# Per-tile routing tables moved to one tile per partition, with a ones-matmul to spread them and a repacked scratch area

A Trainium2 kernel in raw Bass, reviewed for correctness before it was run.

## The reference

~~~python
import numpy as np
import jax
import jax.numpy as jnp
def _softmax(x, axis=-1):
    return jax.nn.softmax(x, axis=axis)
def _gelu(x):
    return jax.nn.gelu(x, approximate=True)
def _silu(x):
    return jax.nn.silu(x)
def _sigmoid(x):
    return jax.nn.sigmoid(x)
def _layernorm(x, axis=-1, eps=1e-05):
    m = jnp.mean(x, axis=axis, keepdims=True)
    v = jnp.var(x, axis=axis, keepdims=True)
    return (x - m) / jnp.sqrt(v + eps)
def _scatter_add(tgt, idx, src, axis=0):
    return tgt.at[idx].add(src)
def _segment_sum(src, seg, n):
    return jax.ops.segment_sum(src, seg, n)
kernel_name = 'mk_adaln_ffn_d2_seqx_r4_a8d78d'
def setup_inputs(seed: int=0):
    np.random.seed(seed)
    _w = jnp.asarray
    def _rec_inputs():
        import jax
        import jax.numpy as jnp
        _rk = jax.random.key(seed)
        x = -7.109e-05 + 0.9999 * jax.random.normal(jax.random.fold_in(_rk, 1), (8, 512, 256), jnp.float32)
        _lenS = 512 - jax.random.randint(jax.random.fold_in(_rk, 7), (8,), 0, max(1, 512 // 4) + 1, jnp.int32)
        _lenS2 = 512 - jax.random.randint(jax.random.fold_in(_rk, 8), (8,), 0, max(1, 512 // 4) + 1, jnp.int32)
        itok_B_0_3 = jax.random.randint(jax.random.fold_in(_rk, 11), (8,), 0, 4, jnp.int32)
        itok_B_0_8 = jax.random.randint(jax.random.fold_in(_rk, 12), (8,), 0, 9, jnp.int32)
        return (x, itok_B_0_3, itok_B_0_8)
    x, itok_B_0_3, itok_B_0_8 = _rec_inputs()
    def _L0_cond_setup():
        import jax, jax.numpy as jnp
        import numpy as np
        D = 256
        RANK = 16
        ALPHA = 16.0
        SCALING = ALPHA / RANK
        N_LANG = 4
        B, S = (32, 512)
        key = jax.random.key(seed)
        k1, k2, k3, k4, k5 = jax.random.split(key, 5)
        x = jax.random.normal(k1, (B, S, D), dtype=jnp.float32)
        language_ids = jax.random.randint(k2, (B,), 0, N_LANG, dtype=jnp.int32)
        lora_A = jax.random.normal(k3, (N_LANG, RANK, D), dtype=jnp.float32) * 0.02
        lora_B = jax.random.normal(k4, (N_LANG, D, RANK), dtype=jnp.float32) * 0.02
        lang_embed = jax.random.normal(k5, (N_LANG, D), dtype=jnp.float32) * 0.02
        return {'x': x, 'language_ids': language_ids, 'lora_A': lora_A, 'lora_B': lora_B, 'lang_embed': lang_embed}
    _L0_cond_all = _L0_cond_setup()
    _L0_cond_in = {k: v for k, v in _L0_cond_all.items() if k in ('lora_A', 'lora_B', 'lang_embed')}
    del _L0_cond_all
    def _L0_ffn_setup():
        import jax, jax.numpy as jnp
        import numpy as np
        QMAX = 127.0
        def _ste_round(v):
            return v + jax.lax.stop_gradient(jnp.round(v) - v)
        def _act_fake_quant(x, clip_factor):
            scale = jax.nn.sigmoid(clip_factor) * jnp.max(jnp.abs(x)) / QMAX
            return jnp.clip(_ste_round(x / scale), -QMAX - 1.0, QMAX) * scale
        def _weight_fake_quant(w):
            scale = jnp.max(jnp.abs(w), axis=1, keepdims=True) / QMAX
            return jnp.clip(_ste_round(w / scale), -QMAX - 1.0, QMAX) * scale
        key = jax.random.key(seed)
        k1, k2, k3, k4 = jax.random.split(key, 4)
        B, S, H, I = (8, 2048, 256, 704)
        return {'x': jax.random.normal(k1, (B, S, H), dtype=jnp.float32), 'clip_x': jnp.full((1,), 4.0, dtype=jnp.float32), 'clip_down': jnp.full((1,), 4.0, dtype=jnp.float32), 'w_gate': jax.random.normal(k2, (I, H), dtype=jnp.float32) * 0.02, 'w_up': jax.random.normal(k3, (I, H), dtype=jnp.float32) * 0.02, 'w_down': jax.random.normal(k4, (H, I), dtype=jnp.float32) * 0.02}
    _L0_ffn_all = _L0_ffn_setup()
    _L0_ffn_in = {k: v for k, v in _L0_ffn_all.items() if k in ('clip_x', 'clip_down', 'w_gate', 'w_up', 'w_down')}
    del _L0_ffn_all
    def _L1_cond_setup():
        import jax, jax.numpy as jnp
        import numpy as np
        LN_EPS = 1e-05
        key = jax.random.key(seed)
        ks = jax.random.split(key, 8)
        B, S, H, A, L = (32, 512, 256, 64, 10)
        return {'hidden_states': jax.random.normal(ks[0], (B, S, H), dtype=jnp.float32), 'language_ids': jax.random.randint(ks[1], (B,), 0, L, dtype=jnp.int64), 'W1': jax.random.normal(ks[2], (L, H, A), dtype=jnp.float32) * (1.0 / np.sqrt(H)), 'b1': jnp.zeros((L, A), dtype=jnp.float32), 'W2': jax.random.normal(ks[3], (L, A, H), dtype=jnp.float32) * (1.0 / np.sqrt(A)), 'b2': jnp.zeros((L, H), dtype=jnp.float32), 'gamma': jnp.ones((L, H), dtype=jnp.float32), 'beta': jnp.zeros((L, H), dtype=jnp.float32)}
    _L1_cond_all = _L1_cond_setup()
    _L1_cond_in = {k: v for k, v in _L1_cond_all.items() if k in ('W1', 'b1', 'W2', 'b2', 'gamma', 'beta')}
    del _L1_cond_all
    def _L1_ffn_setup():
        import jax, jax.numpy as jnp
        import numpy as np
        NUM_EXPERTS_TOTAL = 9
        TOP_K = 2
        key = jax.random.key(seed)
        k0, k1, k2, k3, k4 = jax.random.split(key, 5)
        B, S, H, I = (2, 512, 256, 704)
        E = NUM_EXPERTS_TOTAL
        x = jax.random.normal(k0, (B, S, H), dtype=jnp.float32)
        Wr = jax.random.normal(k1, (H, E), dtype=jnp.float32) * 0.02
        Wg = jax.random.normal(k2, (E, H, I), dtype=jnp.float32) * 0.02
        Wu = jax.random.normal(k3, (E, H, I), dtype=jnp.float32) * 0.02
        Wd = jax.random.normal(k4, (E, I, H), dtype=jnp.float32) * 0.02
        return {'x': x, 'Wr': Wr, 'Wg': Wg, 'Wu': Wu, 'Wd': Wd}
    _L1_ffn_all = _L1_ffn_setup()
    _L1_ffn_in = {k: v for k, v in _L1_ffn_all.items() if k in ('Wr', 'Wg', 'Wu', 'Wd')}
    del _L1_ffn_all
    return {'x': x, 'itok_B_0_3': itok_B_0_3, 'itok_B_0_8': itok_B_0_8, 'L0_cond_lora_A': _L0_cond_in['lora_A'], 'L0_cond_lora_B': _L0_cond_in['lora_B'], 'L0_cond_lang_embed': _L0_cond_in['lang_embed'], 'L0_ffn_clip_x': _L0_ffn_in['clip_x'], 'L0_ffn_clip_down': _L0_ffn_in['clip_down'], 'L0_ffn_w_gate': _L0_ffn_in['w_gate'], 'L0_ffn_w_up': _L0_ffn_in['w_up'], 'L0_ffn_w_down': _L0_ffn_in['w_down'], 'L1_cond_W1': _L1_cond_in['W1'], 'L1_cond_b1': _L1_cond_in['b1'], 'L1_cond_W2': _L1_cond_in['W2'], 'L1_cond_b2': _L1_cond_in['b2'], 'L1_cond_gamma': _L1_cond_in['gamma'], 'L1_cond_beta': _L1_cond_in['beta'], 'L1_ffn_Wr': _L1_ffn_in['Wr'], 'L1_ffn_Wg': _L1_ffn_in['Wg'], 'L1_ffn_Wu': _L1_ffn_in['Wu'], 'L1_ffn_Wd': _L1_ffn_in['Wd']}
def reference(x, itok_B_0_3, itok_B_0_8, L0_cond_lora_A, L0_cond_lora_B, L0_cond_lang_embed, L0_ffn_clip_x, L0_ffn_clip_down, L0_ffn_w_gate, L0_ffn_w_up, L0_ffn_w_down, L1_cond_W1, L1_cond_b1, L1_cond_W2, L1_cond_b2, L1_cond_gamma, L1_cond_beta, L1_ffn_Wr, L1_ffn_Wg, L1_ffn_Wu, L1_ffn_Wd):
    import jax
    import jax.numpy as jnp
    def _L0_cond_ref(x, language_ids, lora_A, lora_B, lang_embed):
        import jax, jax.numpy as jnp
        import numpy as np
        D = 256
        RANK = 16
        ALPHA = 16.0
        SCALING = ALPHA / RANK
        N_LANG = 4
        B, S = (32, 512)
        A = lora_A[language_ids]
        Bm = lora_B[language_ids]
        emb = lang_embed[language_ids]
        t = jnp.einsum('bsd,brd->bsr', x, A)
        lora_out = jnp.einsum('bsr,bdr->bsd', t, Bm) * SCALING
        return lora_out + emb[:, None, :]
    def _L0_ffn_ref(x, clip_x, clip_down, w_gate, w_up, w_down):
        import jax, jax.numpy as jnp
        import numpy as np
        QMAX = 127.0
        def _ste_round(v):
            return v + jax.lax.stop_gradient(jnp.round(v) - v)
        def _act_fake_quant(x, clip_factor):
            scale = jax.nn.sigmoid(clip_factor) * jnp.max(jnp.abs(x)) / QMAX
            return jnp.clip(_ste_round(x / scale), -QMAX - 1.0, QMAX) * scale
        def _weight_fake_quant(w):
            scale = jnp.max(jnp.abs(w), axis=1, keepdims=True) / QMAX
            return jnp.clip(_ste_round(w / scale), -QMAX - 1.0, QMAX) * scale
        xq = _act_fake_quant(x, clip_x[0])
        gate = jnp.einsum('bsh,ih->bsi', xq, _weight_fake_quant(w_gate))
        up = jnp.einsum('bsh,ih->bsi', xq, _weight_fake_quant(w_up))
        h = _act_fake_quant(jax.nn.silu(gate) * up, clip_down[0])
        return jnp.einsum('bsi,hi->bsh', h, _weight_fake_quant(w_down))
    def _L1_cond_ref(hidden_states, language_ids, W1, b1, W2, b2, gamma, beta):
        import jax, jax.numpy as jnp
        import numpy as np
        LN_EPS = 1e-05
        w1 = W1[language_ids]
        w2 = W2[language_ids]
        h = jnp.einsum('bsh,bha->bsa', hidden_states, w1) + b1[language_ids][:, None, :]
        h = jax.nn.relu(h)
        adapted = jnp.einsum('bsa,bah->bsh', h, w2) + b2[language_ids][:, None, :]
        x = hidden_states + adapted
        mean = jnp.mean(x, axis=-1, keepdims=True)
        var = jnp.mean(jnp.square(x - mean), axis=-1, keepdims=True)
        normed = (x - mean) * jax.lax.rsqrt(var + LN_EPS)
        return normed * gamma[language_ids][:, None, :] + beta[language_ids][:, None, :]
    def _L1_ffn_ref(x, Wr, Wg, Wu, Wd):
        import jax, jax.numpy as jnp
        import numpy as np
        NUM_EXPERTS_TOTAL = 9
        TOP_K = 2
        B, S, H = x.shape
        E = NUM_EXPERTS_TOTAL
        T = B * S
        logits = jnp.einsum('bsh,he->bse', x, Wr)
        probs = jax.nn.softmax(logits, axis=-1)
        topk_w, topk_idx = jax.lax.top_k(probs, TOP_K)
        topk_w = topk_w / jnp.sum(topk_w, axis=-1, keepdims=True)
        xf = x.reshape(T, H)
        wf = topk_w.reshape(T, TOP_K)
        idxf = topk_idx.reshape(T, TOP_K)
        cw = jnp.zeros((T, E), dtype=x.dtype).at[jnp.arange(T)[:, None], idxf].add(wf)
        gate = jax.nn.silu(jnp.einsum('th,ehi->tei', xf, Wg))
        hidden = gate * jnp.einsum('th,ehi->tei', xf, Wu)
        out = jnp.einsum('tei,eih,te->th', hidden, Wd, cw)
        return out.reshape(B, S, H)
    x = x + _L0_ffn_ref(_L0_cond_ref(x, itok_B_0_3, L0_cond_lora_A, L0_cond_lora_B, L0_cond_lang_embed), L0_ffn_clip_x, L0_ffn_clip_down, L0_ffn_w_gate, L0_ffn_w_up, L0_ffn_w_down)
    x = x + _L1_ffn_ref(_L1_cond_ref(x, itok_B_0_8, L1_cond_W1, L1_cond_b1, L1_cond_W2, L1_cond_b2, L1_cond_gamma, L1_cond_beta), L1_ffn_Wr, L1_ffn_Wg, L1_ffn_Wu, L1_ffn_Wd)
    return x
_drawn_inputs = setup_inputs
def setup_inputs(seed=0):
    import zlib
    import numpy as np
    out = dict(_drawn_inputs(seed))
    spreads = {'L1_cond_b1': (0.0, 2.0),
     'L1_cond_b2': (0.0, 2.0),
     'L1_cond_gamma': (1.0, 0.6),
     'L1_cond_beta': (0.0, 2.0)}
    factors = {'L0_cond_lora_A': 8.0,
     'L0_cond_lora_B': 8.0,
     'L0_cond_lang_embed': 8.0,
     'L0_ffn_w_gate': 8.0,
     'L0_ffn_w_up': 8.0,
     'L0_ffn_w_down': 8.0,
     'L1_cond_W1': 27.208,
     'L1_cond_W2': 24.544,
     'L1_ffn_Wr': 23.944,
     'L1_ffn_Wg': 21.336,
     'L1_ffn_Wu': 8.0,
     'L1_ffn_Wd': 8.0}
    for name, (base, spread) in spreads.items():
        noise = np.random.default_rng([zlib.crc32(name.encode()), seed]).standard_normal(out[name].shape)
        drawn = base * np.exp(spread * noise) if base else spread * noise
        out[name] = jnp.asarray(drawn.astype(out[name].dtype))
    for name, factor in factors.items():
        out[name] = (out[name] * factor).astype(out[name].dtype)
    return out
~~~

## The kernel before

This version passed the check below.

Parts that the change does not touch are left out, as marked.

~~~python
from contextlib import ExitStack
import concourse.bass as bass
from concourse import mybir
P = 128
T = 4096
H = 256
I = 704
NB = 8
E = 9
REG = T + P
TILES = T * 2 // P + E - 1
DUMMY = E * REG
ROWS = DUMMY + P
PAY = 260
EC = E + 1
EW = 4 * I + 6 * H
MAGIC = 12582912.0
ALU = mybir.AluOpType
ACT = mybir.ActivationFunctionType
F32 = mybir.dt.float32
BF16 = mybir.dt.bfloat16
I32 = mybir.dt.int32
F16 = mybir.dt.float16
AX = mybir.AxisListType.X
AXY = mybir.AxisListType.XY
RMAX = bass.bass_isa.ReduceOp.max
CW = [P] * 5 + [I - 5 * P]
PW = [2 * I, 2 * I, 6 * H]
EXPO = 0x7F800000
SLOT = 6 * H
SOLO = 5
AHEAD = 6
def build_program(nc, xT, id0, id1, loraA, loraB, emb, clips, wg, wu, wd, W1, b1, W2, b2, gam, bet,
                  LT, Wr, Wg, Wu, Wd, out):
    ctx = ExitStack()
    with ctx:
        Xs = nc.dram_tensor("rows", (ROWS, PAY), F32, kind="Internal").ap()
        big = ctx.enter_context(nc.sbuf_tensor("big", [P, E * EW], F32))
        small = ctx.enter_context(nc.sbuf_tensor("small", [P, 14000], F32))
        ps = ctx.enter_context(nc.psum_tensor("ps", [P, 8, 512], F32))
# ... lines 41 to 61 left out
        onesf = carve(small, a, [P])
        identb = carve(small, a, [P], BF16)
        tri = carve(small, a, [P], BF16)
        onesb = carve(small, a, [P], BF16)
        D4 = carve(small, a, [4, E])
        RB = carve(small, a, [E])
        base = carve(small, a, [E])
        mhalf = carve(small, a, [2])
        negm = carve(small, a, [1])
        pcol = carve(small, a, [1])
        first_silu = carve(small, a, [2])
        io72 = carve(small, a, [TILES])
        offI = carve(small, a, [TILES], I32)
        rowI = carve(small, a, [TILES], I32)
        turnI = carve(small, a, [TILES], I32)
        rowF = carve(small, a, [TILES])
        slotF = carve(small, a, [TILES])
        ids = carve(small, a, [16], I32)
        cl = carve(small, a, [2])
        sig = carve(small, a, [2])
        sc = carve(small, a, [16])
        swg = carve(small, a, [3, 6])
        rwg = carve(small, a, [3, 6])
        cs = carve(small, a, [2, 6])
        mx = carve(small, a, [NB])
        hmx = carve(small, a, [NB * 3])
        SD = carve(small, a, [2])
        wd_at = a[0]
        wdT = carve(small, a, [6, H], BF16)
        WrS = carve(small, a, [2, E])
        padT = carve(small, a, [PAY])
# ... lines 93 to 110 left out
        AT = carve(small, a, [NB, 32])
        BT = carve(big, [1400], [NB, H])
# ... lines 113 to 147 left out
        OH = carve(small, a, [2, 36], BF16)
        posI = [carve(small, a, [2, 4], I32) for _ in range(4)]
        cmp9, hot9 = [carve(small, a, [E, E]) for _ in range(2)]
        a[0] = max(a[0], stages_end)
        xk = carve(small, a, [2, 512])
        TG = carve(small, a, [NB, P + 2 * EC])
        bWr = carve(small, a, [NB * E])
        W2G = carve(small, a, [NB * EC])
        eps2 = carve(small, a, [2])
        gb = carve(small, a, [2, 32])
        assert a[0] <= 14000, a
        al = [32768]
        LTs = carve(big, al, [NB, 134])
        al = [0]
        GT, BW = [carve(big, al, [NB, 2, E]) for _ in range(2)]
        a = [common]
        ag = [common]
        hTE = [carve(small, ag, [11, P], F16) for _ in range(2)]
        GE = carve(small, a, [TILES, E])
        GA = carve(small, a, [TILES, E])
        tt9 = [carve(small, a, [E]) for _ in range(7)]
        t72 = [carve(small, a, [TILES]) for _ in range(3)]
        srt9 = carve(small, a, [E, E])
        one_of = carve(small, a, [TILES, E])
        u_at = a[0]
        U = [carve(small, a, [TILES]) for _ in range(3)]
        assert a[0] <= pay_at
        xs = [carve(small, a, [PAY]) for _ in range(5)]
        xh = [carve(small, a, [2, H], F16) for _ in range(2)]
        xsT = [carve(small, a, [4, P], F16) for _ in range(2)]
        hid = [carve(small, a, [I]) for _ in range(2)]
        hh = [carve(small, a, [2 * I], F16) for _ in range(2)] + [carve(small, [wd_at], [2 * I], F16)]
        yw = [carve(small, a, [H]) for _ in range(3)]
        wt = [carve(small, a, [4]) for _ in range(9)]
        tok = [carve(small, a, [1], I32) for _ in range(9)]
        hc = [carve(small, a, [4]) for _ in range(4)]
        a[0] += -a[0] % 8
# ... lines 185 to 198 left out
        assert eb[0] <= 7 * EW + 1536
        def early(first, later):
            return lambda t: (first if t < SOLO else later)[t % len(later)]
        hB = bigf[:, 0:8 * 3072].rearrange("p (b c n) -> p b c n", b=8, c=6)
        cT = bigf[:, 8 * 3072:8 * 3072 + 8192].rearrange("p (b c) -> p b c", b=8)
        stage = bigf[:, 8 * EW:8 * EW + 4352]
        stg = stage[:, 0:1536].rearrange("p (c n) -> p c n", c=6)
        stu = stage[:, 1536:3072].rearrange("p (c n) -> p c n", c=6)
        std = bigf[:, 32768:32768 + 1408].rearrange("p (c n) -> p c n", c=2)
        qg = stage[:, 3072:3072 + 768].bitcast(BF16).rearrange("p (c n) -> p c n", c=6)
        qd = stage[:, 0:704].bitcast(BF16).rearrange("p (c n) -> p c n", c=2)
        stage_bf = stage[:, 0:768].bitcast(BF16)
        names = ("const edge ids wg wu wr wd clip gb lt pad baseI par rgp xbp wt pt pc gu pd px hd ad rk htopp xp gate up dn "
                 "gt tT cT wev sig xm sil ub w2g hy hu x1 relu sq bsc ex w2s hsum hhi xhi sg ha hhi2 "
                 "wq mx rg sc cs xb xq prod prodp hmx dg one hq x1T yl vpe g rstd id aff lgt rt df oh place pos route "
                 "pm perm first tb rowI slotF offI turnI oneof U hsc lo xlo xsT hid hsc2 hlo2 yw wc w "
                 "pad0 pad1 add0 add1 xk0 xk1 xst0 xst1 xst2 par0 par1 par2 hT0 hT1 hT2 xs0 xs1 xs2 xs3 xs4 "
                 "hl0 hl1 hl2 hl3").split()
        names += [f"in{b}" for b in range(NB)] + [f"hp{n}" for n in range(AHEAD)]
        names += [f"sc{b}{t}" for b in range(4) for t in range(4)]
        S = {n: ctx.enter_context(nc.semaphore("s_" + n)) for n in names}
        class Once:
            def __init__(self, e):
                self.e, self.seen, self.n = e, {}, {}
            def wait_ge(self, name, value):
                if value > self.seen.get(name, 0):
                    self.seen[name] = value
                    self.e.wait_ge(S[name], value)
            def up(self, name):
                self.n[name] = self.n.get(name, 0) + 1
                return self.n[name]
        POOL_NEG, POOL_PAD, POOL_ID, POOL_IDH, POOL_TG = 6, 17, 18, 19, 22
        WQ = (11, 22, 29)
        KX, KH = 5, 10
        RG_GT, RG_ALL = 4, 7
        XB_SPREAD, XB_WS, XB_UN = 3, 8, 11
        EARLY = 2
# ... lines 236 to 255 left out
        load_at.update({SOLO: 1, SOLO + 1: 1})
        def pieces(t):
            return [n for n, at_ in begin.items() if at_ == t]
        def col(v, n):
# ... lines 260 to 282 left out
        def hB_of(s):
            return hB[:, s // 2, :, 256 * (s % 2):256 * (s % 2) + 256]
        def gate_cols(k):
            return TG[:, :, 0:EC] if k else TG[:, :, EC + P:]
        def per_batch(v):
            return v.rearrange("p (b n) -> p b n", b=NB)
        def bc(v):
            return v.rearrange("p (t a) -> p t a", a=1).to_broadcast([P, 4, E])
        def bc9(v, inner):
            return v.rearrange("p (a n) -> p a n", a=1).to_broadcast([P, E, E]) if inner else v.rearrange(
                "p (n a) -> p n a", a=1).to_broadcast([P, E, E])
        psb = [ps[:, 6 + k, :].bitcast(BF16) for k in range(2)]
        psx = ps[:, 4, :].bitcast(F16)
        oh1, oh2 = [ohF[:, 36 * k:36 * k + 36].rearrange("p (t n) -> p t n", t=4) for k in range(2)]
        posIf = [v.rearrange("p k t -> p (k t)") for v in posI]
        cnt, nt, cum, step9, one9, tmp, nts = tt9
        e72, r72, d72 = t72
        c72 = cum.rearrange("p (a n) -> p a n", a=1).to_broadcast([P, TILES, E])
        a72 = step9.rearrange("p (a n) -> p a n", a=1).to_broadcast([P, TILES, E])
        i72 = io72.rearrange("p (t a) -> p t a", a=1).to_broadcast([P, TILES, E])
        rest = slice(SOLO, TILES)
        xs_, xh_, xsT_, hid_, hh_, hTE_ = early(xse, xs), early(xhe, xh), early(xsTe, xsT), early(hide, hid), early(hhe, hh), early(hTEe, hTE)
        yw_, wt_, tok_, hc_of = early(yw_e, yw), early(wte, wt), early(toke, tok), early(hce, hc)
        ST = 16
        last = NB - 1
        block = ctx.enter_context(nc.Block())
        @block.sync
        def _(e):
            w = Once(e)
            def load_x(b):
                e.dma_start(xin[:, b], xT[:, :, 512 * b:512 * b + 512].rearrange("c p n -> p c n")).then_inc(S[f"in{b}"], 16)
            def load_lora(b):
                w.wait_ge("ids", 32)
                v = e.value_load(ids[0:1, b:b + 1], min_val=0, max_val=3)
                s = S[f"in{b}"]
# ... lines 318 to 359 left out
            def load_piece(n):
                k, j = divmod(n, 3)
                w.wait_ge("perm", 1)
                if n < AHEAD:
                    w.wait_ge("hq", hq_after(ST - 1))
                elif k < E - 1:
                    w.wait_ge("lo", n - 2 if n >= AHEAD + 3 else 0)
                else:
                    w.wait_ge("lo", n if j else 0)
                    wait_rows()
                if k not in ranked:
# ... lines 371 to 379 left out
            def load_rows(t):
                if t < SOLO:
                    w.wait_ge("first", 1)
                    w.wait_ge("hq", hq_after(ST - 1))
                    w.wait_ge("pd", ST)
# ... lines 385 to 387 left out
                else:
                    w.wait_ge("rowI", 1)
                    wait_rows()
                    if t >= SOLO + 5:
# ... lines 392 to 477 left out
        def _(e):
# ... lines 479 to 506 left out
            def rank(b):
                oh = OH[:, b % 2, :]
                w.wait_ge("oh", b + 1)
                w.wait_ge("pos", b)
                w.wait_ge("xb", XB_UN)
                for t in range(5):
# ... lines 513 to 560 left out
            def piece_top(n):
# ... lines 562 to 564 left out
                else:
                    w.wait_ge("hsc", sc_after(n - 1))
                if n == 3:
                    w.wait_ge("sq", ST)
                e.matmul(top(n), onesb, col(wsb, n), start=True, stop=True).then_inc(S["htopp"], 1)
            def turn_rows(t):
                w.wait_ge("xlo", t + 1)
                w.wait_ge("xhi", t + 1)
                w.wait_ge("const", POOL_IDH)
                w.wait_ge("xsT", t)
                w.wait_ge("sq", ST)
                for k in range(4):
                    m = e.transpose(psx[:, P * k:P * k + P], xh_(t)[:, k // 2, P * (k % 2):P * (k % 2) + P], identh)
                m.then_inc(S["xp"], 1)
            def converted(t, j):
                w.wait_ge("hhi", last_piece(t, j) + 1)
                w.wait_ge("lo", last_piece(t, j) + 1)
            def proj(t, j):
                if j == 0 and t >= SOLO:
                    w.wait_ge("offI", 1)
                    off[t] = e.value_load(offI[0:1, t:t + 1], min_val=0, max_val=(E - 1) * 2 * EW)
                w.wait_ge("xsT", t + 1)
                w.wait_ge(("sg", "hid")[j], t)
                if t == 0:
                    w.wait_ge("x1T", ST)
                    w.wait_ge("sq", ST - 1)
                    w.wait_ge("relu", ST)
                converted(t, j)
                o = off[t] if t >= SOLO else 0
                for h in range(2):
                    for n, (k, xp, wp) in enumerate([(k, *c) for k in range(2) for c in ((0, 0), (0, 1), (1, 0))]):
                        m = e.matmul(ps[:, 2 * j + h, 0:352], xsT_(t)[:, 2 * xp + k, :],
                                     bigh[:, bass.ds(o + wp * EW + (2 * j + k) * I + 352 * h, 352)], start=(n == 0), stop=(n == 5))
                m.then_inc(S[("gate", "up")[j]], 1)
            def down(t):
                w.wait_ge(f"hT{t % 3}", 16 * use(t, 3))
                w.wait_ge("yw", t)
                converted(t, 2)
                o = off[t] if t >= SOLO else 0
                terms = [(5, 0, 5), (5, 1, 5)] + [x for c in range(5) for x in ((c, 0, c), (c, 1, c), (6 + c, 0, c))]
                for n, (hc_, wp, c) in enumerate(terms):
                    m = e.matmul(ps[:, 7, 0:H], hTE_(t)[:, hc_, :], bigh[:, bass.ds(o + wp * EW + 4 * I + H * c, H)],
                                 start=(n == 0), stop=(n == len(terms) - 1))
                m.then_inc(S["dn"], 1)
            project(0)
            project(1)
            turn(0)
            expand(0)
            for i in range(2, NB + 1):
                if i < NB:
# ... lines 615 to 627 left out
            w.wait_ge("xb", XB_SPREAD)
            e.matmul(ps[:, 6, 256:336], onesf[0:80, :], spread[0:80, 0:80], start=True, stop=True).then_inc(S["xbp"], 1)
            w.wait_ge("edge", 2)
            w.wait_ge("rg", RG_ALL)
# ... lines 632 to 660 left out
                if i >= 5 and i % 2 == 1:
                    rank((i - 5) // 2)
            logits_and_rows(ST - 1)
            adapter_in(ST - 1)
            adapter_out(ST - 1)
            rank(6)
            piece_top(0)
            piece_top(1)
            turn_rows(0)
            proj(0, 0)
            piece_top(2)
            rank(last)
            for t in range(TILES + 3):
                if 0 < t < TILES:
                    proj(t, 0)
                for n in pieces(t - 1):
                    piece_top(n)
                if t + 1 < TILES:
                    turn_rows(t + 1)
                if t >= 3:
                    down(t - 3)
                if t < TILES:
                    proj(t, 1)
        @block.scalar
        def _(e):
            w = Once(e)
            def evac_t(b):
                w.wait_ge("pt", b + 1)
                w.wait_ge("pc", b - 1)
                e.activation(tT[0:16, b % 2, :], ps[0:16, b % 2, :], ACT.Copy).then_inc(S["tT"], 1)
            def evac_c(b):
# ... lines 692 to 751 left out
            def piece_sum(n):
# ... lines 753 to 755 left out
                if n >= 9:
                    w.wait_ge("lo", AHEAD)
                e.activation(halves_out(n)[0], slot_in(n), ACT.Square, accum_out=col(wsum, n)).then_inc(S["hsum"], 1)
                w.wait_ge("hsum", 2 * n + 1)
                e.activation(col(wsb, n), col(wsum, n), ACT.Copy).then_inc(S["hsum"], 1)
            def piece_hi(n):
                w.wait_ge("hsc", sc_after(n))
                e.activation(halves_out(n)[0], slot_in(n), ACT.Copy, scale=col(wsc, n)).then_inc(S["hhi"], 1)
            def x_hi(t):
# ... lines 765 to 767 left out
            def silu(t):
# ... lines 769 to 771 left out
                else:
                    w.wait_ge("hsc", sc_after(0) + 1)
                w.wait_ge("hlo2", t - 1)
                e.activation(hid_(t).rearrange("p (a n) -> p a n", a=2), ps[:, 0:2, 0:352], ACT.Silu, scale=factor(t, 0)).then_inc(S["sg"], 1)
            def h_bound(t):
                w.wait_ge("hid", t + 1)
                w.wait_ge(f"hT{t % 3}", 16 * (t // 3))
                w.wait_ge("w", t - 3)
                e.activation(hh_(t)[:, 0:I], hid_(t), ACT.Abs, accum_out=hc_of(t)[:, 0:1]).then_inc(S["ha"], 1)
            def h_hi(t):
                w.wait_ge("hsc2", 3 * t + 3)
                e.activation(hh_(t)[:, 0:I], hid_(t), ACT.Copy, scale=hc_of(t)[:, 2:3]).then_inc(S["hhi2"], 1)
            evac_t(0)
# ... lines 785 to 838 left out
            piece_sum(2)
            second_weight(last)
            piece_hi(2)
            w.wait_ge("ex", NB)
            e.activation(first_silu[:, 1:2], pcol, ACT.Silu)
            x_hi(1)
            for t in range(TILES + 1):
                if t >= 1:
                    h_bound(t - 1)
                if t + 2 < TILES:
                    x_hi(t + 2)
                if t >= 1:
                    h_hi(t - 1)
                if t < TILES:
                    silu(t)
                for n in pieces(t):
                    piece_sum(n)
                for n in pieces(t - 1):
                    piece_hi(n)
        @block.vector
        def _(e):
            w = Once(e)
            placed = {}
            def quantise_w(j):
                st, sem, n, qb = ((stg, "wg", 6, qg), (stu, "wu", 6, qg), (std, "wd", 2, qd))[j]
                w.wait_ge(sem, 16 if j == 2 else 32)
                w.wait_ge("edge", 4)
                e.tensor_reduce(swg[:, j, 0:n], st, AX, ALU.max, apply_absolute_value=True).then_inc(S["wq"], 1)
                w.wait_ge("wq", w.up("wq"))
                e.tensor_scalar(swg[:, j, 0:n], swg[:, j, 0:n], 1.0 / 127.0, None, ALU.mult).then_inc(S["wq"], 1)
                w.wait_ge("wq", w.up("wq"))
                e.reciprocal(rwg[:, j, 0:n], swg[:, j, 0:n]).then_inc(S["wq"], 1)
                w.wait_ge("wq", w.up("wq"))
                for c in range(n):
                    e.tensor_scalar(st[:, c, :], st[:, c, :], rwg[:, j, c:c + 1], MAGIC, ALU.mult, ALU.add).then_inc(S["wq"], 1)
                    m = w.up("wq")
                w.wait_ge("wq", m)
                e.tensor_scalar(st, st, MAGIC + 127.0, MAGIC - 128.0, ALU.min, ALU.max).then_inc(S["wq"], 1)
                w.wait_ge("wq", w.up("wq"))
                w.wait_ge("wt", j)
                e.tensor_scalar(qb, st, MAGIC, None, ALU.subtract).then_inc(S["wq"], 1)
                assert w.up("wq") == WQ[j]
            def largest_c(b):
                w.wait_ge("cT", b + 1)
                e.tensor_reduce(mx[:, b:b + 1], cT[:, b, :], AX, ALU.max, apply_absolute_value=True).then_inc(S["mx"], 1)
            def scale(at_, parts, n):
                e.tensor_reduce(sc[:, at_:at_ + 1], parts, AX, ALU.max).then_inc(S["sc"], 1)
                w.wait_ge("sc", w.up("sc"))
                w.wait_ge("const", POOL_ID)
                e.tensor_scalar(spread, ident, sc[:, at_:at_ + 1], None, ALU.mult).then_inc(S["sc"], 1)
                w.up("sc")
                w.wait_ge("par", n + 1)
                e.tensor_reduce(sc[:, at_ + 1:at_ + 2], ps[:, 7, 0:P], AX, ALU.max).then_inc(S["sc"], 1)
                w.wait_ge("sc", w.up("sc"))
                w.wait_ge("sig", 1)
# ... lines 894 to 897 left out
            def clip_x(b):
                w.wait_ge("xm", b + 1)
                w.wait_ge("gu", 6 * (b - 1))
                e.tensor_scalar(xq[:, b % 2, :], cT[:, b, :], MAGIC + 127.0, MAGIC, ALU.min, ALU.subtract).then_inc(S["xq"], 1)
                w.wait_ge("xq", 2 * b + 1)
                e.tensor_scalar(xq[:, b % 2, :], xq[:, b % 2, :], -128.0, None, ALU.max).then_inc(S["xq"], 1)
            def top_of_pair(p):
                w.wait_ge(*prod_after(2 * p))
                w.wait_ge(*prod_after(2 * p + 1))
                e.tensor_reduce(hmx[:, p:p + 1], hB[:, p // 3, 2 * (p % 3):2 * (p % 3) + 2], AXY, ALU.max,
                                apply_absolute_value=True).then_inc(S["hmx"], 1)
            def residual(s):
                w.wait_ge("pd", s + 1)
# ... lines 911 to 917 left out
            def clip_h(s):
                if s < EARLY:
                    w.wait_ge("hy", s + 1)
                    w.wait_ge("gu", 6 * NB)
                    e.tensor_scalar(hq[:, s % 2], hB_of(s), MAGIC + 127.0, MAGIC, ALU.min, ALU.subtract).then_inc(S["hq"], 1)
                    w.wait_ge("hq", 2 * s + 1)
                    e.tensor_scalar(hq[:, s % 2], hq[:, s % 2], -128.0, None, ALU.max).then_inc(S["hq"], 1)
                else:
                    w.wait_ge("hu", s - EARLY + 1)
                    e.tensor_scalar(hq[:, s % 2], hq[:, s % 2], 255.0, -128.0, ALU.min, ALU.add).then_inc(S["hq"], 1)
            def variance(s):
                r = s % 2
# ... lines 930 to 933 left out
            def positions(b):
# ... lines 935 to 937 left out
                e.tensor_tensor(pos, ps[:, 6, 128:164].rearrange("p (t n) -> p t n", t=4),
                                base.rearrange("p (a n) -> p a n", a=1).to_broadcast([P, 4, E]), ALU.add).then_inc(S["place"], 1)
                w.wait_ge("place", b + 1)
                e.tensor_tensor(base, ps[:, 6, 192:201], base, ALU.add).then_inc(S["pos"], 1)
            def gain(s):
                b, r = s // 2, s % 2
# ... lines 944 to 1003 left out
            def payload(b):
# ... lines 1005 to 1015 left out
                w.wait_ge("rt", m_poh)
                e.tensor_reduce(pk, poh.rearrange("p (a n) -> p a n", n=E), AX, ALU.add).then_inc(S["rt"], 1)
                m_pk = w.up("rt")
                w.wait_ge("rt", m_rws)
# ... lines 1020 to 1026 left out
            def order_experts():
                w.wait_ge("pos", 6)
                e.tensor_tensor(key, base, RB, ALU.subtract).then_inc(S["pm"], 1)
                w.wait_ge("pm", w.up("pm"))
                e.scalar_tensor_tensor(key, key, 16.0, D4[:, 0, :], ALU.mult, ALU.add).then_inc(S["pm"], 1)
                w.wait_ge("pm", w.up("pm"))
                e.tensor_tensor(cmp9, bc9(key, True), bc9(key, False), ALU.is_gt).then_inc(S["pm"], 1)
                w.wait_ge("pm", w.up("pm"))
                e.tensor_reduce(key, cmp9, AX, ALU.add).then_inc(S["pm"], 1)
                w.wait_ge("pm", w.up("pm"))
                e.tensor_tensor(hot9, bc9(key, True), bc9(io9, False), ALU.is_equal).then_inc(S["pm"], 1)
                w.wait_ge("pm", w.up("pm"))
                e.tensor_tensor(cmp9, hot9, bc9(io9, True), ALU.mult).then_inc(S["pm"], 1)
                w.wait_ge("pm", w.up("pm"))
                e.tensor_reduce(perm[:, 0:E], cmp9, AX, ALU.add).then_inc(S["pm"], 1)
                w.wait_ge("pm", w.up("pm"))
                e.tensor_copy(permI, perm[:, 0:E]).then_inc(S["perm"], 1)
            def first_tiles():
                e.tensor_scalar(row5, perm[:, 0:1], float(REG), None, ALU.mult).then_inc(S["pm"], 1)
                w.wait_ge("pm", w.up("pm"))
                e.tensor_scalar(rowF[:, 0:SOLO], io72[:, 0:SOLO], 128.0, row5, ALU.mult, ALU.add).then_inc(S["pm"], 1)
                w.wait_ge("pm", w.up("pm"))
                e.tensor_copy(rowI[:, 0:SOLO], rowF[:, 0:SOLO])
                e.tensor_scalar(slotF[:, 0:SOLO], rowF[:, 0:SOLO], pcol, None, ALU.add).then_inc(S["first"], 1)
            def piece_scale(n):
                un = col(wun, n)
                w.wait_ge("htopp", n + 1)
                e.tensor_scalar(un.bitcast(I32), top(n).bitcast(I32), 1, EXPO, ALU.logical_shift_right, ALU.bitwise_and).then_inc(S["hsc"], 1)
                w.wait_ge("hsc", w.up("hsc"))
                e.tensor_scalar(un, un, 2.0 ** -113, 2.0 ** 49, ALU.max, ALU.mult).then_inc(S["hsc"], 1)
                w.wait_ge("hsc", w.up("hsc"))
                e.reciprocal(col(wsc, n), un).then_inc(S["hsc"], 1)
                assert w.up("hsc") == sc_after(n)
                if n % 3 < 2:
                    e.tensor_scalar(col(wunx, n), un, xsc[:, 4:5], None, ALU.mult).then_inc(S["hsc"], 1)
                    w.up("hsc")
            def piece_lo(n, part):
# ... lines 1064 to 1068 left out
                if part[-1] == 1:
                    m.then_inc(S["lo"], 1)
            def unscale(n):
                k, j = divmod(n, 3)
                src = col(wun if j == 2 else wunx, n)
                t0 = -(-16 * k // 3)
                w.wait_ge("hsc", sc_after(n) + (j < 2))
                w.wait_ge("U", n - 2)
                w.wait_ge("oneof", 1)
                e.scalar_tensor_tensor(U[j][:, t0:TILES], one_of[:, t0:TILES, k], src, U[j][:, t0:TILES], ALU.mult, ALU.add).then_inc(S["U"], 1)
            def table_counts():
                e.tensor_tensor(cnt, base, RB, ALU.subtract).then_inc(S["tb"], 1)
                m = w.up("tb")
                e.memset(one9, 1.0).then_inc(S["tb"], 1)
                m_one = w.up("tb")
                w.wait_ge("tb", m)
                e.tensor_scalar(tmp, cnt, 1.0 / 128, 127.0 / 256, ALU.mult, ALU.add).then_inc(S["tb"], 1)
                w.wait_ge("tb", w.up("tb"))
                e.tensor_scalar(nt, tmp, MAGIC, MAGIC, ALU.add, ALU.subtract).then_inc(S["tb"], 1)
                m = w.up("tb")
                e.tensor_tensor(step9, perm[:, 1:E + 1], perm[:, 0:E], ALU.subtract).then_inc(S["tb"], 1)
                m_step = w.up("tb")
                w.wait_ge("tb", m)
                e.tensor_tensor(srt9, hot9, bc9(nt, True), ALU.mult).then_inc(S["tb"], 1)
                w.wait_ge("tb", w.up("tb"))
                e.tensor_reduce(nts, srt9, AX, ALU.add).then_inc(S["tb"], 1)
                m = w.up("tb")
                w.wait_ge("tb", m_step)
                e.tensor_scalar(step9, step9, float(REG), None, ALU.mult).then_inc(S["tb"], 1)
                m_step = w.up("tb")
                w.wait_ge("tb", m_step)
                e.scalar_tensor_tensor(step9, nts, -128.0, step9, ALU.mult, ALU.add).then_inc(S["tb"], 1)
                placed["step9"] = w.up("tb")
                e.tensor_tensor_scan(cum, one9, nts, 0.0, ALU.mult, ALU.add).then_inc(S["tb"], 1)
                placed["cum"] = w.up("tb")
            def table_rows():
                w.wait_ge("tb", placed["cum"])
                e.tensor_tensor(GE, i72, c72, ALU.is_ge).then_inc(S["tb"], 1)
                w.wait_ge("tb", w.up("tb"))
                w.wait_ge("tb", placed["step9"])
                e.tensor_tensor(GA, GE, a72, ALU.mult).then_inc(S["tb"], 1)
                w.wait_ge("tb", w.up("tb"))
                e.tensor_reduce(r72, GA, AX, ALU.add).then_inc(S["tb"], 1)
                w.wait_ge("tb", w.up("tb"))
                e.scalar_tensor_tensor(r72, io72, 128.0, r72, ALU.mult, ALU.add).then_inc(S["tb"], 1)
                w.wait_ge("tb", w.up("tb"))
                e.tensor_scalar(rowF[:, rest], r72[:, rest], row5, float(DUMMY), ALU.add, ALU.min).then_inc(S["tb"], 1)
                w.wait_ge("tb", w.up("tb"))
                e.tensor_copy(rowI[:, rest], rowF[:, rest]).then_inc(S["rowI"], 1)
                e.tensor_scalar(slotF[:, rest], rowF[:, rest], pcol, None, ALU.add).then_inc(S["slotF"], 1)
            def table_experts():
                e.tensor_reduce(e72, GE, AX, ALU.add).then_inc(S["tb"], 1)
                w.wait_ge("tb", w.up("tb"))
                e.tensor_scalar(d72[:, 0:1], e72[:, 0:1], float(E), None, ALU.is_equal)
                e.tensor_tensor(d72[:, 1:TILES], e72[:, 1:TILES], e72[:, 0:TILES - 1], ALU.subtract).then_inc(S["tb"], 1)
                w.wait_ge("tb", w.up("tb"))
                e.scalar_tensor_tensor(d72, e72, float(E), d72, ALU.is_equal, ALU.add).then_inc(S["tb"], 1)
                m = w.up("tb")
                w.wait_ge("tb", m)
                e.tensor_scalar(e72, e72, float(E - 1), float(2 * EW), ALU.min, ALU.mult).then_inc(S["tb"], 1)
                w.wait_ge("tb", w.up("tb"))
                e.tensor_copy(offI, e72).then_inc(S["offI"], 1)
                e.tensor_copy(turnI, d72).then_inc(S["turnI"], 1)
            def table_scales():
                e.tensor_scalar(one_of[:, :, 0:1], GE[:, :, 0:1], -1.0, 1.0, ALU.mult, ALU.add)
                e.tensor_tensor(one_of[:, :, 1:E - 1], GE[:, :, 0:E - 2], GE[:, :, 1:E - 1], ALU.subtract)
                e.tensor_copy(one_of[:, :, E - 1], GE[:, :, E - 2])
                e.memset(small[:, u_at:u_at + 3 * TILES], 0.0).then_inc(S["oneof"], 1)
                for n in range(3):
                    unscale(n)
            def x_lo(t):
                w.wait_ge("xhi", t + 1)
                w.wait_ge("xp", t - 1)
                e.tensor_tensor(xh_(t)[:, 1, :], xs_(t)[:, 0:H], xh_(t)[:, 0, :], ALU.subtract).then_inc(S["xlo"], 1)
            def evac_rows(t):
                w.wait_ge("xp", t + 1)
                w.wait_ge("up", t - 1)
                e.tensor_copy(xsT_(t), psx[:, 0:4 * P].rearrange("p (k n) -> p k n", k=4)).then_inc(S["xsT"], 1)
            def unscaled(t, j):
                if t >= SOLO:
                    w.wait_ge("U", last_piece(t, j) + 1)
                else:
                    w.wait_ge("hsc", sc_after(j) + (j < 2))
            def times(t):
                v = hid_(t).rearrange("p (a n) -> p a n", a=2)
                w.wait_ge("sg", t + 1)
                w.wait_ge("up", t + 1)
                unscaled(t, 1)
                e.scalar_tensor_tensor(v, ps[:, 2:4, 0:352], factor(t, 1), v, ALU.mult, ALU.mult).then_inc(S["hid"], 1)
            def h_scale(t):
                c = hc_of(t)
                w.wait_ge("ha", t + 1)
                w.wait_ge("w", t - 3)
                e.tensor_scalar(c[:, 1:2].bitcast(I32), c[:, 0:1].bitcast(I32), EXPO, None, ALU.bitwise_and).then_inc(S["hsc2"], 1)
                w.wait_ge("hsc2", 3 * t + 1)
                e.tensor_scalar(c[:, 1:2], c[:, 1:2], 2.0 ** -100, 2.0 ** -14, ALU.max, ALU.mult).then_inc(S["hsc2"], 1)
                w.wait_ge("hsc2", 3 * t + 2)
                e.reciprocal(c[:, 2:3], c[:, 1:2]).then_inc(S["hsc2"], 1)
            def h_lo(t):
                w.wait_ge("hhi2", t + 1)
                w.wait_ge(f"hT{t % 3}", 16 * (t // 3))
                for o, a_, b_ in ((I, 5 * P, I), (6 * P, 0, 5 * P)):
                    m = e.scalar_tensor_tensor(hh_(t)[:, o:o + b_ - a_], hid_(t)[:, a_:b_], hc_of(t)[:, 2:3], hh_(t)[:, a_:b_], ALU.mult, ALU.subtract)
                m.then_inc(S["hlo2"], 1)
            def finish(t):
                w.wait_ge("w", t + 1)
# ... lines 1175 to 1177 left out
                unscaled(t, 2)
                e.tensor_scalar(yw_(t), ps[:, 7, 0:H], wt_(t)[:, 3:4], factor(t, 2), ALU.mult, ALU.mult).then_inc(S["yw"], 1)
            for z in (wgT, wuT):
                e.memset(z[:, :, I:6 * P], 0.0).then_inc(S["edge"], 1)
# ... lines 1182 to 1194 left out
            for k in range(2):
                wr_ = WrS[:, k:k + 1, :].to_broadcast([P, NB, E])
                for to, at_ in ((GT, 130), (BW, 132)):
                    e.tensor_tensor(to[:, :, k, :], wr_, LTs[:, :, at_ + k:at_ + k + 1].to_broadcast([P, NB, E]), ALU.mult).then_inc(S["rg"], 1)
            w.wait_ge("mx", NB)
            scale(0, mx, 0)
            w.wait_ge("sc", KX)
            for j in range(2):
                e.tensor_scalar(cs[:, j, :], swg[:, j, :], sc[:, 0:1], None, ALU.mult).then_inc(S["cs"], 1)
            w.wait_ge("rgp", 1)
            e.tensor_copy(bWr, ps[:, 5, 0:NB * E]).then_inc(S["rg"], 1)
# ... lines 1206 to 1208 left out
            w.wait_ge("gb", 32)
            e.tensor_reduce(xsc[0:80, 0:2], gb[0:80], AX, ALU.max, apply_absolute_value=True).then_inc(S["xb"], 1)
            w.wait_ge("xb", w.up("xb"))
            e.scalar_tensor_tensor(xsc[0:80, 2:3], xsc[0:80, 0:1], 16.0, xsc[0:80, 1:2], ALU.mult, ALU.max).then_inc(S["xb"], 1)
            w.wait_ge("xb", w.up("xb"))
            e.tensor_scalar(spread[0:80, 0:80], ident[0:80, 0:80], xsc[0:80, 2:3], None, ALU.mult).then_inc(S["xb"], 1)
            assert w.up("xb") == XB_SPREAD
            clip_x(0)
            w.wait_ge("xbp", 1)
            e.tensor_reduce(xsc[:, 6:7], ps[:, 6, 256:336], AX, ALU.max).then_inc(S["xb"], 1)
            w.wait_ge("xb", w.up("xb"))
            e.tensor_scalar(xsc[:, 4:5].bitcast(I32), xsc[:, 6:7].bitcast(I32), EXPO, None, ALU.bitwise_and).then_inc(S["xb"], 1)
            w.wait_ge("xb", w.up("xb"))
            e.tensor_scalar(xsc[:, 4:5], xsc[:, 4:5], 2.0 ** -60, 2.0 ** -13, ALU.max, ALU.mult).then_inc(S["xb"], 1)
# ... lines 1223 to 1446 left out
def kernel(x, itok_B_0_3, itok_B_0_8, L0_cond_lora_A, L0_cond_lora_B, L0_cond_lang_embed, L0_ffn_clip_x,
# ... lines 1448 to 1488 left out
    for name, a in ins.items():
        a = np.ascontiguousarray(a)
        arrays["in_" + name] = a
        aps[name] = nc.dram_tensor("in_" + name, a.shape, mb.dt.from_np(a.dtype), kind="ExternalInput").ap()
    out = nc.dram_tensor("out_0", (4096 + 128, 256), mb.dt.float32, kind="ExternalOutput").ap()
# ... lines 1494 to 1498 left out
~~~

## The change

The tables that give each of the 72 expert tiles its first row, weight offset, expert turn and expert number were built as [72, 9] arrays repeated on every partition. The new code lets partition p compute the four numbers of tile p with [P, 9] and [P, 1] operations, places them on a diagonal, and has TensorE sum the diagonal against ones so that every partition gets all 72 values in PSUM bank 6. This removes the wide Vector passes over GE and GA, and the GE, GA and t72 buffers. ScalarE also converts finished weight pieces before it sums the next ones.

~~~diff
--- before.py
+++ after.py
@@ -73,9 +73,9 @@
         io72 = carve(small, a, [TILES])
         offI = carve(small, a, [TILES], I32)
         rowI = carve(small, a, [TILES], I32)
         turnI = carve(small, a, [TILES], I32)
-        rowF = carve(small, a, [TILES])
+        rowF = carve(small, a, [SOLO])
         slotF = carve(small, a, [TILES])
         ids = carve(small, a, [16], I32)
         cl = carve(small, a, [2])
         sig = carve(small, a, [2])
@@ -162,12 +162,12 @@
         GT, BW = [carve(big, al, [NB, 2, E]) for _ in range(2)]
         a = [common]
         ag = [common]
         hTE = [carve(small, ag, [11, P], F16) for _ in range(2)]
-        GE = carve(small, a, [TILES, E])
-        GA = carve(small, a, [TILES, E])
-        tt9 = [carve(small, a, [E]) for _ in range(7)]
-        t72 = [carve(small, a, [TILES]) for _ in range(3)]
+        tt9 = [carve(small, a, [E]) for _ in range(10)]
+        of_tile = carve(small, a, [4])
+        reached = carve(small, a, [4])
+        on_diagonal = carve(small, a, [4, TILES])
         srt9 = carve(small, a, [E, E])
         one_of = carve(small, a, [TILES, E])
         u_at = a[0]
         U = [carve(small, a, [TILES]) for _ in range(3)]
@@ -210,9 +210,9 @@
         stage_bf = stage[:, 0:768].bitcast(BF16)
         names = ("const edge ids wg wu wr wd clip gb lt pad baseI par rgp xbp wt pt pc gu pd px hd ad rk htopp xp gate up dn "
                  "gt tT cT wev sig xm sil ub w2g hy hu x1 relu sq bsc ex w2s hsum hhi xhi sg ha hhi2 "
                  "wq mx rg sc cs xb xq prod prodp hmx dg one hq x1T yl vpe g rstd id aff lgt rt df oh place pos route "
-                 "pm perm first tb rowI slotF offI turnI oneof U hsc lo xlo xsT hid hsc2 hlo2 yw wc w "
+                 "pm perm first tb otile tbp rowI slotF offI turnI oneof U hsc lo xlo xsT hid hsc2 hlo2 yw wc w "
                  "pad0 pad1 add0 add1 xk0 xk1 xst0 xst1 xst2 par0 par1 par2 hT0 hT1 hT2 xs0 xs1 xs2 xs3 xs4 "
                  "hl0 hl1 hl2 hl3").split()
         names += [f"in{b}" for b in range(NB)] + [f"hp{n}" for n in range(AHEAD)]
         names += [f"sc{b}{t}" for b in range(4) for t in range(4)]
@@ -294,13 +294,11 @@
         psb = [ps[:, 6 + k, :].bitcast(BF16) for k in range(2)]
         psx = ps[:, 4, :].bitcast(F16)
         oh1, oh2 = [ohF[:, 36 * k:36 * k + 36].rearrange("p (t n) -> p t n", t=4) for k in range(2)]
         posIf = [v.rearrange("p k t -> p (k t)") for v in posI]
-        cnt, nt, cum, step9, one9, tmp, nts = tt9
-        e72, r72, d72 = t72
-        c72 = cum.rearrange("p (a n) -> p a n", a=1).to_broadcast([P, TILES, E])
-        a72 = step9.rearrange("p (a n) -> p a n", a=1).to_broadcast([P, TILES, E])
-        i72 = io72.rearrange("p (t a) -> p t a", a=1).to_broadcast([P, TILES, E])
+        cnt, nt, cum, step9, one9, tmp, nts, at_or_past, past, way = tt9
+        eye72 = ident[:, 0:TILES].rearrange("p (a n) -> p a n", a=1).to_broadcast([P, 4, TILES])
+        ps_row, ps_off, ps_turn, ps_expert = [ps[:, 6, TILES * n:TILES * n + TILES] for n in range(4)]
         rest = slice(SOLO, TILES)
         xs_, xh_, xsT_, hid_, hh_, hTE_ = early(xse, xs), early(xhe, xh), early(xsTe, xsT), early(hide, hid), early(hhe, hh), early(hTEe, hTE)
         yw_, wt_, tok_, hc_of = early(yw_e, yw), early(wte, wt), early(toke, tok), early(hce, hc)
         ST = 16
@@ -595,8 +593,12 @@
                     for n, (k, xp, wp) in enumerate([(k, *c) for k in range(2) for c in ((0, 0), (0, 1), (1, 0))]):
                         m = e.matmul(ps[:, 2 * j + h, 0:352], xsT_(t)[:, 2 * xp + k, :],
                                      bigh[:, bass.ds(o + wp * EW + (2 * j + k) * I + 352 * h, 352)], start=(n == 0), stop=(n == 5))
                 m.then_inc(S[("gate", "up")[j]], 1)
+            def tables():
+                w.wait_ge("otile", 1)
+                w.wait_ge("pos", NB)
+                e.matmul(ps[:, 6, 0:4 * TILES], onesf, on_diagonal.rearrange("p a n -> p (a n)"), start=True, stop=True).then_inc(S["tbp"], 1)
             def down(t):
                 w.wait_ge(f"hT{t % 3}", 16 * use(t, 3))
                 w.wait_ge("yw", t)
                 converted(t, 2)
@@ -672,8 +674,10 @@
             rank(last)
             for t in range(TILES + 3):
                 if 0 < t < TILES:
                     proj(t, 0)
+                if t == 1:
+                    tables()
                 for n in pieces(t - 1):
                     piece_top(n)
                 if t + 1 < TILES:
                     turn_rows(t + 1)
@@ -850,12 +854,12 @@
                 if t >= 1:
                     h_hi(t - 1)
                 if t < TILES:
                     silu(t)
+                for n in pieces(t - 1):
+                    piece_hi(n)
                 for n in pieces(t):
                     piece_sum(n)
-                for n in pieces(t - 1):
-                    piece_hi(n)
         @block.vector
         def _(e):
             w = Once(e)
             placed = {}
@@ -1100,40 +1104,51 @@
                 e.scalar_tensor_tensor(step9, nts, -128.0, step9, ALU.mult, ALU.add).then_inc(S["tb"], 1)
                 placed["step9"] = w.up("tb")
                 e.tensor_tensor_scan(cum, one9, nts, 0.0, ALU.mult, ALU.add).then_inc(S["tb"], 1)
                 placed["cum"] = w.up("tb")
+                w.wait_ge("tb", placed["cum"])
+                e.tensor_scalar(at_or_past, cum, pcol, None, ALU.is_le).then_inc(S["tb"], 1)
+                m_at = w.up("tb")
+                e.tensor_scalar(past, cum, pcol, None, ALU.is_lt).then_inc(S["tb"], 1)
+                m_past = w.up("tb")
+                w.wait_ge("tb", m_at)
+                w.wait_ge("tb", placed["step9"])
+                e.tensor_tensor(way, at_or_past, step9, ALU.mult).then_inc(S["tb"], 1)
+                m_way = w.up("tb")
+                e.tensor_reduce(of_tile[:, 3:4], at_or_past, AX, ALU.add).then_inc(S["tb"], 1)
+                m_e = w.up("tb")
+                w.wait_ge("tb", m_past)
+                e.tensor_reduce(reached[:, 0:1], past, AX, ALU.add).then_inc(S["tb"], 1)
+                m_p = w.up("tb")
+                w.wait_ge("tb", m_way)
+                e.tensor_reduce(reached[:, 1:2], way, AX, ALU.add).then_inc(S["tb"], 1)
+                m_r = w.up("tb")
+                w.wait_ge("tb", m_e)
+                e.tensor_scalar(of_tile[:, 1:2], of_tile[:, 3:4], float(E - 1), float(2 * EW), ALU.min, ALU.mult).then_inc(S["tb"], 1)
+                w.up("tb")
+                w.wait_ge("tb", m_p)
+                e.tensor_tensor(reached[:, 2:3], of_tile[:, 3:4], reached[:, 0:1], ALU.subtract).then_inc(S["tb"], 1)
+                m_d = w.up("tb")
+                w.wait_ge("tb", m_r)
+                e.scalar_tensor_tensor(reached[:, 3:4], pcol, 128.0, reached[:, 1:2], ALU.mult, ALU.add).then_inc(S["tb"], 1)
+                m_r = w.up("tb")
+                w.wait_ge("tb", m_d)
+                e.scalar_tensor_tensor(of_tile[:, 2:3], of_tile[:, 3:4], float(E), reached[:, 2:3], ALU.is_equal, ALU.add).then_inc(S["tb"], 1)
+                w.up("tb")
+                w.wait_ge("tb", m_r)
+                e.tensor_scalar(of_tile[:, 0:1], reached[:, 3:4], row5, float(DUMMY), ALU.add, ALU.min).then_inc(S["tb"], 1)
+                w.wait_ge("tb", w.up("tb"))
+                e.tensor_tensor(on_diagonal, eye72, of_tile.rearrange("p (n a) -> p n a", a=1).to_broadcast([P, 4, TILES]), ALU.mult).then_inc(S["otile"], 1)
             def table_rows():
-                w.wait_ge("tb", placed["cum"])
-                e.tensor_tensor(GE, i72, c72, ALU.is_ge).then_inc(S["tb"], 1)
-                w.wait_ge("tb", w.up("tb"))
-                w.wait_ge("tb", placed["step9"])
-                e.tensor_tensor(GA, GE, a72, ALU.mult).then_inc(S["tb"], 1)
-                w.wait_ge("tb", w.up("tb"))
-                e.tensor_reduce(r72, GA, AX, ALU.add).then_inc(S["tb"], 1)
-                w.wait_ge("tb", w.up("tb"))
-                e.scalar_tensor_tensor(r72, io72, 128.0, r72, ALU.mult, ALU.add).then_inc(S["tb"], 1)
-                w.wait_ge("tb", w.up("tb"))
-                e.tensor_scalar(rowF[:, rest], r72[:, rest], row5, float(DUMMY), ALU.add, ALU.min).then_inc(S["tb"], 1)
-                w.wait_ge("tb", w.up("tb"))
-                e.tensor_copy(rowI[:, rest], rowF[:, rest]).then_inc(S["rowI"], 1)
-                e.tensor_scalar(slotF[:, rest], rowF[:, rest], pcol, None, ALU.add).then_inc(S["slotF"], 1)
+                w.wait_ge("tbp", 1)
+                e.tensor_copy(rowI[:, rest], ps_row[:, rest]).then_inc(S["rowI"], 1)
+                e.tensor_scalar(slotF[:, rest], ps_row[:, rest], pcol, None, ALU.add).then_inc(S["slotF"], 1)
             def table_experts():
-                e.tensor_reduce(e72, GE, AX, ALU.add).then_inc(S["tb"], 1)
-                w.wait_ge("tb", w.up("tb"))
-                e.tensor_scalar(d72[:, 0:1], e72[:, 0:1], float(E), None, ALU.is_equal)
-                e.tensor_tensor(d72[:, 1:TILES], e72[:, 1:TILES], e72[:, 0:TILES - 1], ALU.subtract).then_inc(S["tb"], 1)
-                w.wait_ge("tb", w.up("tb"))
-                e.scalar_tensor_tensor(d72, e72, float(E), d72, ALU.is_equal, ALU.add).then_inc(S["tb"], 1)
-                m = w.up("tb")
-                w.wait_ge("tb", m)
-                e.tensor_scalar(e72, e72, float(E - 1), float(2 * EW), ALU.min, ALU.mult).then_inc(S["tb"], 1)
-                w.wait_ge("tb", w.up("tb"))
-                e.tensor_copy(offI, e72).then_inc(S["offI"], 1)
-                e.tensor_copy(turnI, d72).then_inc(S["turnI"], 1)
+                e.tensor_copy(offI, ps_off).then_inc(S["offI"], 1)
+                e.tensor_copy(turnI, ps_turn).then_inc(S["turnI"], 1)
             def table_scales():
-                e.tensor_scalar(one_of[:, :, 0:1], GE[:, :, 0:1], -1.0, 1.0, ALU.mult, ALU.add)
-                e.tensor_tensor(one_of[:, :, 1:E - 1], GE[:, :, 0:E - 2], GE[:, :, 1:E - 1], ALU.subtract)
-                e.tensor_copy(one_of[:, :, E - 1], GE[:, :, E - 2])
+                e.tensor_tensor(one_of, ps_expert.rearrange("p (t a) -> p t a", a=1).to_broadcast([P, TILES, E]),
+                                io9.rearrange("p (a n) -> p a n", a=1).to_broadcast([P, TILES, E]), ALU.is_equal)
                 e.memset(small[:, u_at:u_at + 3 * TILES], 0.0).then_inc(S["oneof"], 1)
                 for n in range(3):
                     unscale(n)
             def x_lo(t):
~~~

## The check

The check is the build for the chip, then a run in the instruction-level simulator with its race detector on. The run must end, and the outputs must be finite and agree with the reference within bounds. The ways it can end:

A. it passes
B. a data race: two accesses to the same memory (SBUF, PSUM or DRAM) that nothing orders, a PSUM bank conflict among them
C. a semaphore race: a wait that different increments can meet, or an increment or clear that is not ordered with a wait and can change what the wait sees
D. deadlock or hang: instructions wait on each other for ever, whether the build finds the cycle, the simulator stops, or the run times out
E. NaN or inf turns up in an output or on the way
F. wrong values: finite, but they differ from the reference by more than the check allows
G. a read of memory that was never written or still holds another tile's data, or an access out of bounds
H. the build refuses the kernel: no space, an operand or instruction that the hardware rules do not allow, or a check of the builder such as low-precision accumulation
I. the chip stops the program with an error

## The review, before the run

**SBUF layout, the place that deserves the least trust.** `a = [common]` and `ag = [common]` start at the same word, so `hTE` overlays whatever `a` carves next. Each `hTE` buffer is 11·128 fp16 values, or 704 words, so the two cover words 0 to 1408 from `common`.

- **Before:** GE and GA took 1296 words, `tt9` ended at 1359 and `t72` at 1575. `srt9` ended at 1656, `one_of` spanned 1656–2304 and `U` 2304–2520. Of what this cursor carves, `hTE` covered only tables that were dead by then.
- **After:** `tt9` ends at 90, `of_tile` and `reached` at 98, `on_diagonal` at 386 and `srt9` at 467. `one_of` spans 467–1115, `U` 1115–1331, and `xs[0]` begins at 1331.

So `one_of` straddles both `hTE` buffers. All of `U` and the first 77 words of `xs[0]` lie inside `hTE[1]`. These three are live in the expert loop. `assert a[0] <= pay_at` cannot see this, because `a` only shrank. No visible line compares `ag[0]` with `one_of` or `u_at`.

**What orders the overlap.** From t = 5 on, `hTE_` selects these buffers, and they are filled by the transfers that the `hT` semaphores count. Such a transfer must follow `h_lo(t)`, which increments `hlo2`.

- ScalarE runs `h_hi(t)` and then `silu(t+1)`, which reads `factor(t+1, 0)`. That is presumably a column of `U[0]` for tiles past SOLO, since `unscaled` waits on `U` there. Nothing visible makes the transfer wait for `sg`, and the wait of `silu(t+1)` on `hlo2` is only for ≥ t. Its read and the transfer's write are unordered.
- VectorE's `unscale(n)` reads `one_of` and rewrites `U[j][:, t0:TILES]` for later pieces, with no wait on `hT`.
- A row load into `xs[0]` can also meet a transfer into `hTE[1]`.

Even under lucky timing the scales become pairs of fp16 values, so wrong numbers would follow. The race comes first.

**Table arithmetic, safe.**
- `cum <= pcol` is the old `GE`. `cum < pcol` equals `cum <= pcol-1`, so the difference gives the turn.
- Row, offset and turn keep their formulas. Rows of `ident[:, 0:TILES]` above 71 are zero, so the extra partitions add nothing.
- Values up to 69632 are summed with zeros, so they stay exact in fp32.
- `one_of` is now all zero for unused tiles (expert number 9). Their hidden rows become 0, and the 2^-100 floor keeps the reciprocal finite.

**Semaphore counts, safe.** All eleven new `tb` increments have a matching `w.up("tb")`. Each dependent operation waits for its producer, and `on_diagonal` waits for the last count. `otile` and `tbp` each count one.

**PSUM bank 6.** The output is 288 fp32 columns, which fits one 2 KiB bank, with `start=True`. `tables()` waits for `pos` ≥ NB, so the reads by `positions` are finished. The Trainium skill's PSUM page says two engines in one bank and quadrant collide even at different columns. The address of `top(n)` therefore matters, and it is not shown. Its wait on `sq` at n = 3 suggests a bank other than 6.

**Operands.** Each new Vector instruction has at most one PSUM tensor, and the evacuations write SBUF.

**Deadlock.** PE reaches `tables()` after `proj(1, 0)`, so VectorE must finish `evac_rows(1)` and the first pieces before `table_rows` waits for `tbp`. That call order is hidden. The split into four table functions makes a suitable place plausible.

**ScalarE reorder, safe.** `piece_hi(n)` for `pieces(t - 1)` needs only the `hsum` of earlier pieces, through `piece_top` and `piece_scale`.

**Alignment.** `rowF` shrank by 67 words, which is not a multiple of 8. If `common` is not realigned in hidden code, the destination of the `hT` transfers could be refused. A hidden assertion on `ag` would also stop the build.

Chances: A 4%, B 66%, C 1%, D 8%, E 3%, F 10%, G 1%, H 6%, I 1%.

Forecast: B.

## The result

The version failed with a data race.

~~~text
RaceCondition: Single-core race (core 0)
WRITE(small) without proper synchronization with prior op READ(small) which is Activation instruction #293, but this WRITE is only synchronized with Activation instructions through #292. The current op is SDMA packets on HWDGE queue of SP (qSPDynamicHW) engines 0,1,2,3,4,5,6,7,8,9,10,11,12,13,14,15 (#172 on engine 0).
Prior Instruction I-19590 : ACT Activation wait:S[s_hlo2]>=7 out=[dt.float32@small_set+6063:[[14000, 128], [1, 704]]] in=[dt.float32@ps_set:[[4096, 128], [512, 2], [1, 352]], 0, dt.float32@small_set+3531:[[14000, 128], [1, 1]], 0] func=ActivationFunctionType.Silu  update:S[s_sg]++1
Current Instruction I-997 :  SP DmaTransposeAnt wait:S[s_dn]>=5 out=[dt.float16@small_set+6224:[[28000, 128], [128, 11], [1, 128]]] in=[dt.float16@small_set+16350:[[28000, 128], [1, 1408]]] tile_src_rows=16 tile_src_cols=128  update:S[s_hT1]+=16
~~~

## The repair

A later version passed the same check. Against the failing version:

~~~diff
--- before.py
+++ after.py
@@ -162,18 +162,19 @@
         GT, BW = [carve(big, al, [NB, 2, E]) for _ in range(2)]
         a = [common]
         ag = [common]
         hTE = [carve(small, ag, [11, P], F16) for _ in range(2)]
         tt9 = [carve(small, a, [E]) for _ in range(10)]
         of_tile = carve(small, a, [4])
         reached = carve(small, a, [4])
         on_diagonal = carve(small, a, [4, TILES])
         srt9 = carve(small, a, [E, E])
+        a[0] = max(a[0], common + 2 * 11 * P // 2)
         one_of = carve(small, a, [TILES, E])
         u_at = a[0]
         U = [carve(small, a, [TILES]) for _ in range(3)]
         assert a[0] <= pay_at
         xs = [carve(small, a, [PAY]) for _ in range(5)]
         xh = [carve(small, a, [2, H], F16) for _ in range(2)]
         xsT = [carve(small, a, [4, P], F16) for _ in range(2)]
         hid = [carve(small, a, [I]) for _ in range(2)]
         hh = [carve(small, a, [2 * I], F16) for _ in range(2)] + [carve(small, [wd_at], [2 * I], F16)]
~~~

## Why

**The fault.** Both carving cursors begin at the same word: `a = [common]` and `ag = [common]`. The two `hTE` buffers take 11·128 fp16 values each, which is 704 words, so they occupy words 0–1407 from `common`. Whatever `a` carves there must be dead when `hTE` is in use.

Before the change this held. GE and GA (1296 words), `tt9` (63) and `t72` (216) filled words 0–1574, so `one_of` began at 1656 and `U` at 2304. The change removes GE, GA and `t72` (1512 words). It adds 27 words to `tt9`, 8 for `of_tile` and `reached`, and 288 for `on_diagonal`. Everything later moves down by 1189 words: `one_of` to 467, `U` to 1115, `xs[0]` to 1331. `U` now lies wholly inside `hTE[1]`, and `one_of` straddles both buffers.

**Reading the message.** The transfer writes fp16 offset 6224, which is word 3112, for 704 words. If that is `hTE[1]`, `common` is 3112 − 704 = 2408. Two other addresses confirm it:
- `U[0]` then starts at 2408 + 1115 = 3523, and the Activation reads its scale at 3531, which is column 8.
- `hid[0]` starts at 2408 + 3655 = 6063, the printed output address.

The Activation waits for `s_hlo2` ≥ 7, and `silu` has `w.wait_ge("hlo2", t - 1)`, so it is `silu(8)`. That agrees with column 8.

The transfer reads fp16 offset 16350, word 8175, which is `hh[1]`, and raises `s_hT1`. Both fit a tile with t % 3 = 1, namely tile 7.

ScalarE's trip t = 8 issues `h_bound(7)`, `x_hi(10)`, `h_hi(7)`, `silu(8)`. VectorE's `h_lo(7)` waits for `hhi2` ≥ 8, so a transfer that follows `h_lo(7)` is ordered after `h_hi(7)`. That is what "only synchronized with Activation instructions through #292" says. `silu(8)` is the next Activation, #293, and the transfer is not ordered after it. In the older layout this edge was not needed, because the buffers did not touch.

**The repair.** The one new line, `a[0] = max(a[0], common + 2 * 11 * P // 2)`, moves the cursor to `common` + 1408 before `one_of` is carved. `one_of` then takes 1408–2055, `U` 2056–2271 and `xs[0]` starts at 2272, all clear of both `hTE` buffers.

Of what this cursor carves, only `tt9`, `of_tile`, `reached`, `on_diagonal` and `srt9` (words 0–466) remain underneath. In the printed lines these are used only to build the tables. From tile 5 on, `proj` waits for `offI`, which VectorE raises by copying the output of the matmul in `tables()`, so PE has finished reading `on_diagonal` before such a tile's data exists.

The conflicting accesses no longer share bytes, so this cures the fault and does not merely silence the checker. The printed repair holds no other changed line, so the table arithmetic, the new matmul and the ScalarE reorder stand as they were in the version that passed.

**Not settled.** The code that issues the transfer is left out, so its waits other than `s_dn` ≥ 5 are not visible. The list `hTE` may also be extended in lines left out; 7 selects `hTE[1]` for a ring of two or of three. The run stopped at the first race, so it does not show whether the overlaps of `one_of` with `unscale` or of `xs[0]` with a row load would also have been reported.

## On a chip

Yes, by the code's layout: the transfer overwrites all of `U` with fp16 data, and `unscale` only adds to `U`, so `factor(t, 0)` for later tiles would be garbage even if `silu(8)` read its column in time. The Trainium skill's DMA page puts any semaphore wait on the issuing sequencer before dispatch and gives a completion semaphore for what follows; neither can help when live scales and a transfer's destination share bytes. The result would be wrong values, possibly non-finite ones, and nothing in the printed code checks for them; this was not run on a chip.

## The review in hindsight

The forecast was right, and so was the mechanism. The deciding step was recomputing both cursors from `common` and finding that "All of `U` and the first 77 words of `xs[0]` lie inside `hTE[1]`". It then named the exact pair the tool reported: `silu(t+1)` reading a column of `U[0]` against the transfer that follows `h_lo(t)`, here with t = 7.

It also saw why the printed assertion could not catch this: `assert a[0] <= pay_at` bounds `a` only from above, and the fault came from `a` becoming smaller.

Its alignment doubt is closed by the message: the transfer's destination is word 3112, a multiple of 8. The review had left that open as resting on lines not printed, so this is no flaw. The table arithmetic, semaphore counts and ScalarE reorder that it called safe, and the PSUM use that it left partly open, were left untouched by the version that passed.

## What to carry to other kernels

When two allocation cursors start at one address, shrinking or removing a buffer under one of them can be as risky as growing one, because live data behind it may slide under the other cursor's buffers. Recompute every offset after such a change, and list which buffers overlap and until when each is live. An upper-bound assertion on a cursor does not protect an overlay against that cursor becoming smaller. A floor such as the repair's `max(a[0], ...)` keeps what is carved after it clear of the overlay; what is carved before it must still be shown dead when the overlay is used.
